# A change to a kernel

A Trainium2 kernel in Tile. Each change is traced through the code before it is run; then its result is given, and at the end why.

## The inputs

From the reference program:

~~~python
kernel_name = 'mk_seq_postln_d1_jaxref_r4_7b5d95'
~~~

The reference program's inputs, by name, type and shape:

~~~text
L0_attn_x: float32 [32, 512, 256]
L0_attn_norm1_g: float32 [256]
L0_attn_norm1_b: float32 [256]
L0_attn_in_proj_w: float32 [1024, 256]
L0_attn_conv_w: float32 [512, 1, 4]
L0_attn_conv_b: float32 [512]
L0_attn_x_proj_w: float32 [48, 512]
L0_attn_dt_proj_w: float32 [512, 16]
L0_attn_dt_proj_b: float32 [512]
L0_attn_A_log: float32 [512, 16]
L0_attn_D_param: float32 [512]
L0_attn_out_proj_w: float32 [256, 512]
L0_attn_norm2_g: float32 [256]
L0_attn_norm2_b: float32 [256]
L0_attn_mlp_w1: float32 [512, 256]
L0_attn_mlp_b1: float32 [512]
L0_attn_mlp_w2: float32 [256, 512]
L0_attn_mlp_b2: float32 [256]
L0_ffn_gate_w: float32 [8, 256]
L0_ffn_wg: float32 [8, 128, 256]
L0_ffn_wu: float32 [8, 128, 256]
L0_ffn_wd: float32 [8, 256, 128]
L0_ffn_sg: float32 [128, 256]
L0_ffn_su: float32 [128, 256]
L0_ffn_sd: float32 [256, 128]
~~~

## The kernel

This version passes the check below.

~~~python
from contextlib import ExitStack
from functools import partial
import concourse.bass as bass
import concourse.tile as tile
from concourse import mybir
from concourse.masks import make_identity
from concourse._compat import with_exitstack
F32 = mybir.dt.float32
AF = mybir.ActivationFunctionType
ALU = mybir.AluOpType
AX = mybir.AxisListType
PSUM = bass.MemoryType.PSUM
DRAM = bass.MemoryType.DRAM
P = 128
DM = 256
KM = DM // P
DI = 512
NJ = DI // P
NS = 16
R = 16
NTAP = 4
E = 8
EPS = 1e-5
_COLS = [
    ("cw", NJ * NTAP),
    ("cb", NJ),
    ("dtb", NJ),
    ("alog", NJ * NS),
    ("dp", NJ),
    ("g1", KM),
    ("b1", KM),
    ("g2", KM),
    ("b2", KM),
    ("mb1", NJ),
]
_AT = {}
_n = 0
for _name, _w in _COLS:
    _AT[_name] = (_n, _n + _w)
    _n += _w
NCOL = _n
@with_exitstack
def kernel_body(
    ctx: ExitStack,
    tc: tile.TileContext,
    x: bass.AP,
    vecs: bass.AP,
    in_w: bass.AP,
    xp_w: bass.AP,
    dt_w: bass.AP,
    out_w: bass.AP,
    m_w1: bass.AP,
    m_w2: bass.AP,
    m_b2: bass.AP,
    gate_w: bass.AP,
    w_g: bass.AP,
    w_u: bass.AP,
    w_d: bass.AP,
    out: bass.AP,
):
    nc = tc.nc
    NB, S, _ = x.shape
    NC = S // P
    const = ctx.enter_context(tc.tile_pool(name="const", bufs=1))
    xin = ctx.enter_context(tc.tile_pool(name="xin", bufs=2))
    work = ctx.enter_context(tc.tile_pool(name="work", bufs=2))
    small = ctx.enter_context(tc.tile_pool(name="small", bufs=3))
    scr = ctx.enter_context(tc.tile_pool(name="scr", bufs=2, space=DRAM))
    ps = ctx.enter_context(tc.tile_pool(name="ps", bufs=2, space=PSUM))
    vec = const.tile([P, NCOL], F32, name="vec")
    nc.sync.dma_start(vec, vecs)
    def col(name, i):
        a = _AT[name][0] + i
        return vec[:, a : a + 1]
    in_sb = const.tile([P, KM, 2 * DI], F32, name="in_sb")
    nc.sync.dma_start(in_sb, in_w.rearrange("(k p) o -> p k o", p=P))
    xp_sb = const.tile([P, NJ, R + 2 * NS], F32, name="xp_sb")
    nc.scalar.dma_start(xp_sb, xp_w.rearrange("(k p) o -> p k o", p=P))
    dt_sb = const.tile([R, DI], F32, name="dt_sb")
    nc.scalar.dma_start(dt_sb, dt_w)
    ident = const.tile([P, P], F32, name="ident")
    make_identity(nc, ident)
    powers = const.tile([P, NC], F32, name="powers")
    nc.gpsimd.memset(powers, -0.5)
    rank = const.tile([P, NC, E], F32, name="rank")
    for e in range(E):
        nc.gpsimd.memset(rank[:, :, e : e + 1], float(E - e))
    a_neg = const.tile([P, NJ * NS], F32, name="a_neg")
    lo, hi = _AT["alog"]
    nc.scalar.activation(a_neg, vec[:, lo:hi], AF.Exp)
    nc.vector.tensor_scalar_mul(a_neg, a_neg, -1.0)
    half = const.tile([P, NJ * NTAP + NJ], F32, name="half")
    nc.vector.tensor_scalar_mul(half, vec[:, : NJ * NTAP + NJ], 0.5)
    out_sb = const.tile([P, NJ, DM], F32, name="out_sb")
    w1_sb = const.tile([P, KM, 2 * DM], F32, name="w1_sb")
    w2_sb = const.tile([P, NJ, DM], F32, name="w2_sb")
    b2_sb = const.tile([P, DM], F32, name="b2_sb")
    gt_sb = const.tile([P, KM, E], F32, name="gt_sb")
    wg_sb = const.tile([P, KM, E + 1, P], F32, name="wg_sb")
    wu_sb = const.tile([P, KM, E + 1, P], F32, name="wu_sb")
    wd_sb = const.tile([P, E + 1, DM], F32, name="wd_sb")
    def load_late_weights():
        nc.scalar.dma_start(out_sb, out_w.rearrange("(k p) o -> p k o", p=P))
        nc.scalar.dma_start(w1_sb, m_w1.rearrange("(k p) o -> p k o", p=P))
        nc.scalar.dma_start(w2_sb, m_w2.rearrange("(k p) o -> p k o", p=P))
        nc.scalar.dma_start(b2_sb, m_b2.partition_broadcast(P))
        nc.scalar.dma_start(gt_sb, gate_w.rearrange("(k p) e -> p k e", p=P))
        nc.scalar.dma_start(wg_sb, w_g.rearrange("(k p) e f -> p k e f", p=P))
        nc.scalar.dma_start(wu_sb, w_u.rearrange("(k p) e f -> p k e f", p=P))
        nc.scalar.dma_start(wd_sb, w_d)
    def layernorm(src, nm):
        st = small.tile([P, NC, 6], F32, tag="st", name=f"st_{nm}")
        mv = small.tile([P, NC, 2], F32, tag="mv", name=f"mv_{nm}")
        rs = small.tile([P, NC], F32, tag="rs", name=f"rs_{nm}")
        mr = small.tile([P, NC], F32, tag="mr", name=f"mr_{nm}")
        for c in range(NC):
            nc.vector.bn_stats(st[:, c, :], src[:, c, :])
            nc.vector.bn_aggr(mv[:, c, :], st[:, c, :])
        nc.gpsimd.tensor_scalar(rs, mv[:, :, 1], EPS, 1.0, ALU.add, ALU.mult)
        nc.gpsimd.tensor_scalar(mr, mv[:, :, 0], -1.0, 1.0, ALU.mult, ALU.mult)
        nc.gpsimd.tensor_tensor(rs, rs, powers, ALU.pow)
        nc.gpsimd.tensor_tensor(mr, mr, rs, ALU.mult)
        return mr, rs
    def normalize(dst, src, mr, rs, c):
        nc.scalar.activation(
            dst, src, AF.Identity, bias=mr[:, c : c + 1], scale=rs[:, c : c + 1]
        )
    def transposed(get, nm, evacuate):
        pts = [ps.tile([P, S], F32, tag="tk", name=f"tp_{nm}_{k}") for k in range(KM)]
        for c in range(NC):
            src = get(c)
            yield
            for k in range(KM):
                nc.tensor.transpose(
                    pts[k][:, c * P : (c + 1) * P], src[:, k * P : (k + 1) * P], ident
                )
        yield
        for k in range(KM):
            evacuate(k, pts[k])
    def channels(p, w, cols, src):
        for k in range(KM):
            nc.tensor.matmul(
                p, w[:, k, cols], src[:, k, :], start=(k == 0), stop=(k == KM - 1)
            )
    def tokens(p, parts, w, c):
        for j, part in enumerate(parts):
            nc.tensor.matmul(
                p,
                part[:, c * P : (c + 1) * P],
                w[:, j, :],
                start=(j == 0),
                stop=(j == len(parts) - 1),
            )
    def front(b, got):
        xt = xin.tile([P, NC, DM], F32, tag="x", name=f"x_{b}")
        nc.sync.dma_start(xt, x[b].rearrange("(c p) d -> p c d", p=P))
        yield
        mr, rs = layernorm(xt, f"a{b}")
        yield
        xnT = work.tile([P, KM, S], F32, tag="xnT", name=f"xnT_{b}")
        def get(c):
            n = work.tile([P, DM], F32, tag="nrmA", name=f"nrmA_{b}_{c}")
            normalize(n, xt[:, c, :], mr, rs, c)
            return n
        def evac(k, src):
            nc.scalar.activation(
                xnT[:, k, :], src, AF.Identity, bias=col("b1", k), scale=col("g1", k)
            )
        yield from transposed(get, f"a{b}", evac)
        xca = work.tile([P, NJ, S], F32, tag="xc", name=f"xc_{b}")
        xcs = [xca[:, j, :] for j in range(NJ)]
        for j in range(NJ):
            pa = ps.tile([P, S], F32, tag="tk", name=f"pin_{b}_{j}")
            channels(pa, in_sb, slice(j * P, (j + 1) * P), xnT)
            yield
            xp = work.tile([P, NTAP - 1 + S], F32, tag="xpad", name=f"xpad_{b}_{j}")
            nc.gpsimd.memset(xp[:, : NTAP - 1], 0.0)
            nc.scalar.copy(xp[:, NTAP - 1 :], pa)
            w0 = j * NTAP
            nc.scalar.activation(
                pa,
                pa,
                AF.Identity,
                bias=half[:, NJ * NTAP + j : NJ * NTAP + j + 1],
                scale=half[:, w0 + NTAP - 1 : w0 + NTAP],
            )
            for i in range(NTAP - 1):
                nc.vector.scalar_tensor_tensor(
                    pa,
                    xp[:, i : i + S],
                    half[:, w0 + i : w0 + i + 1],
                    pa,
                    ALU.mult,
                    ALU.add,
                )
            yield
            th = work.tile([P, S], F32, tag="thA", name=f"thA_{b}_{j}", bufs=1)
            nc.scalar.activation(th, pa, AF.Tanh)
            yield
            nc.vector.scalar_tensor_tensor(xcs[j], th, 1.0, pa, ALU.add, ALU.mult)
        yield
        pd = ps.tile([P, S], F32, tag="tk", name=f"pdbc_{b}")
        for j in range(NJ):
            nc.tensor.matmul(
                pd[: R + 2 * NS, :],
                xp_sb[:, j, :],
                xcs[j],
                start=(j == 0),
                stop=(j == NJ - 1),
            )
        yield
        dbc = work.tile([R + 2 * NS, S], F32, tag="dbc", name=f"dbc_{b}", bufs=1)
        nc.scalar.copy(dbc, pd[: R + 2 * NS, :])
        rows = scr.tile([2, NS, S], F32, tag="rows", name=f"rows_{b}")
        nc.sync.dma_start(rows.rearrange("a n t -> (a n) t"), dbc[R : R + 2 * NS, :])
        dt = work.tile([P, NJ, S], F32, tag="dt", name=f"dt_{b}")
        dtx = work.tile([P, NJ, S], F32, tag="dtx", name=f"dtx_{b}")
        for j in range(NJ):
            pa = ps.tile([P, S], F32, tag="tk", name=f"pdt_{b}_{j}")
            nc.tensor.matmul(
                pa, dt_sb[:, j * P : (j + 1) * P], dbc[:R, :], start=True, stop=True
            )
            yield
            nc.scalar.activation(dt[:, j, :], pa, AF.Abs, bias=col("dtb", j))
            nc.vector.tensor_scalar(
                dtx[:, j, :], pa, col("dtb", j), 0.0, ALU.add, ALU.max
            )
        nc.scalar.activation(dt, dt, AF.Exp, scale=-1.0)
        nc.scalar.activation(dt, dt, AF.Ln, bias=1.0)
        yield
        for j0 in range(0, NJ, 2):
            js = slice(j0, j0 + 2)
            nc.gpsimd.tensor_tensor(dt[:, js, :], dt[:, js, :], dtx[:, js, :], ALU.add)
            nc.gpsimd.tensor_tensor(dtx[:, js, :], dt[:, js, :], xca[:, js, :], ALU.mult)
            yield
        got[b] = (xt, xnT, xcs, rows, dt, dtx)
    NG = HALF // GN
    steps = [
        (b, h, j, g)
        for b in range(NB)
        for h in range(2)
        for j in range(NJ)
        for g in range(NG)
    ]
    bcs, dxs, us = {}, {}, {}
    def ahead(b, h, j, g):
        rows, dtx = fronts[b][3], fronts[b][5]
        if j == 0:
            bc = work.tile(
                [P, 2, GN, S], F32, tag="bc", name=f"bc_{b}_{h}_{g}", bufs=NG
            )
            n0 = h * HALF + g * GN
            for a in range(2):
                nc.sync.dma_start(
                    bc[:, a, :, :], rows[a, n0 : n0 + GN, :].partition_broadcast(P)
                )
            bcs[g] = bc
        u = work.tile([P, GN, S], F32, tag="u", name=f"u_{b}_{h}_{j}_{g}", bufs=U_BUFS)
        eng, dx = (nc.gpsimd, dtx[:, j, :]) if g == 0 else (nc.vector, dxs[h, j])
        eng.tensor_tensor(
            u,
            dx.unsqueeze(1).to_broadcast([P, GN, S]),
            bcs[g][:, 0, :, :],
            ALU.mult,
        )
        us[g] = u
    def copy_dx(b, h, j):
        dx = ps.tile([P, S], F32, tag="dx", name=f"dx_{b}_{h}_{j}", bufs=1)
        nc.scalar.copy(dx, fronts[b][5][:, j, :])
        dxs[h, j] = dx
    def scan(b):
        xt, xnT, ys, rows, dt, dtx = fronts[b]
        later = []
        def summed(py, u, i):
            nc.tensor.matmul(py, ident, u, start=(i == 0), stop=(i == HALF - 1))
        def skipped(j, py):
            nc.vector.scalar_tensor_tensor(
                ys[j], ys[j], col("dp", j), py, ALU.mult, ALU.add
            )
        def gate(j):
            pz = ps.tile([P, S], F32, tag="mm", name=f"pz_{b}_{j}")
            channels(pz, in_sb, slice(DI + j * P, DI + (j + 1) * P), xnT)
            th = work.tile([P, S], F32, tag="th", name=f"thz_{b}_{j}")
            nc.scalar.activation(th, pz, AF.Tanh, scale=0.5)
            return pz, th
        def gated(j, py, pz, th):
            nc.vector.tensor_tensor(py, ys[j], py, ALU.add)
            nc.vector.scalar_tensor_tensor(th, th, 1.0, pz, ALU.add, ALU.mult)
            nc.vector.scalar_tensor_tensor(ys[j], py, 0.5, th, ALU.mult, ALU.mult)
        per = 2 * NJ * NG
        for k in range(b * per, (b + 1) * per):
            _, h, j, g = steps[k]
            u, bc = us[g], bcs[g]
            if g == 0:
                py = ps.tile([P, S], F32, tag="py", name=f"py_{b}_{h}_{j}", bufs=1)
            if k + 1 < len(steps):
                if g == NG - 1:
                    copy_dx(*steps[k + 1][:3])
                ahead(*steps[k + 1])
            for i in range(GN):
                n = h * HALF + g * GN + i
                pda = ps.tile([P, S], F32, tag="pda", name=f"pda_{b}_{j}_{n}")
                nc.scalar.activation(
                    pda,
                    dt[:, j, :],
                    AF.Exp,
                    scale=a_neg[:, j * NS + n : j * NS + n + 1],
                )
                ui = u[:, i, :]
                nc.vector.tensor_tensor_scan(ui, pda, ui, 0.0, ALU.mult, ALU.add)
            nc.gpsimd.tensor_tensor(u, u, bc[:, 1, :, :], ALU.mult)
            for i in range(GN):
                later.append(partial(summed, py, u[:, i, :], g * GN + i))
            if g == NG - 1:
                if h == 0:
                    later.append(partial(skipped, j, py))
                else:
                    later.append(partial(gated, j, py, *gate(j)))
            while len(later) > LAG:
                later.pop(0)()
            yield
        for f in later:
            f()
    def middle(b, xt, ys, got):
        h = work.tile([P, NC, DM], F32, tag="h", name=f"h_{b}", bufs=1)
        for c in range(NC):
            po = ps.tile([P, S], F32, tag="tk", name=f"po_{b}_{c}")
            tokens(po[:, :DM], ys, out_sb, c)
            yield
            nc.vector.tensor_tensor(h[:, c, :], xt[:, c, :], po[:, :DM], ALU.add)
        mr, rs = layernorm(h, f"b{b}")
        yield
        hT = work.tile([P, KM, S], F32, tag="hT", name=f"hT_{b}", bufs=1)
        def get(c):
            n = work.tile([P, DM], F32, tag="nrmB", name=f"nrmB_{b}_{c}")
            normalize(n, h[:, c, :], mr, rs, c)
            return n
        def evac(k, src):
            nc.scalar.activation(
                hT[:, k, :], src, AF.Identity, bias=col("b2", k), scale=col("g2", k)
            )
        yield from transposed(get, f"b{b}", evac)
        nc.gpsimd.tensor_tensor(h, h, xt, ALU.add)
        nc.gpsimd.tensor_tensor(
            h, h, b2_sb.unsqueeze(1).to_broadcast([P, NC, DM]), ALU.add
        )
        hid = []
        for j0 in range(0, NJ, 2):
            pms = []
            for j in range(j0, j0 + 2):
                pm = ps.tile([P, S], F32, tag="mm", name=f"pm_{b}_{j}")
                channels(pm, w1_sb, slice(j * P, (j + 1) * P), hT)
                pms.append(pm)
            yield
            for j, pm in enumerate(pms, j0):
                t = work.tile([P, S], F32, tag="hid", name=f"hid_{b}_{j}", bufs=HID_BUFS)
                nc.scalar.activation(t, pm, AF.Gelu, bias=col("mb1", j))
                hid.append(t)
        yield
        for c in range(NC):
            po = ps.tile([P, S], F32, tag="tk", name=f"pm2_{b}_{c}")
            tokens(po[:, :DM], hid, w2_sb, c)
            yield
            nc.vector.tensor_tensor(h[:, c, :], h[:, c, :], po[:, :DM], ALU.add)
        got[b] = h
    def route(b, pg):
        wide = [P, NC, E]
        n = NC * E
        def tl(nm, shape):
            return small.tile(shape, F32, tag=nm, name=f"{nm}_{b}", bufs=2)
        def spread(t):
            return t.unsqueeze(2).to_broadcast(wide)
        logit, ex, sc, left, oh = [
            pg[:, i * n : (i + 1) * n].rearrange("p (c e) -> p c e", e=E)
            for i in range(5)
        ]
        m = tl("m", [P, NC])
        s = tl("s", wide)
        nc.vector.tensor_reduce(m, logit, AX.X, ALU.max)
        nc.vector.tensor_tensor(s, logit, spread(m), ALU.subtract)
        nc.scalar.activation(ex, s, AF.Exp)
        yield
        nc.vector.tensor_reduce(m, ex, AX.X, ALU.add)
        nc.vector.reciprocal(m, m)
        nc.vector.tensor_tensor(sc, ex, spread(m), ALU.mult)
        one = tl("one", wide)
        for v in (sc, left):
            nc.vector.tensor_reduce(m, v, AX.X, ALU.max)
            nc.vector.tensor_tensor(oh, v, spread(m), ALU.is_equal)
            nc.vector.tensor_tensor(oh, oh, rank, ALU.mult)
            nc.vector.tensor_reduce(m, oh, AX.X, ALU.max)
            if v is sc:
                nc.vector.tensor_tensor(one, oh, spread(m), ALU.is_equal)
                nc.vector.scalar_tensor_tensor(left, one, -2.0, sc, ALU.mult, ALU.add)
            else:
                nc.vector.tensor_tensor(oh, oh, spread(m), ALU.is_equal)
            yield
        cw = tl("cwt", wide)
        nc.vector.tensor_tensor(one, one, oh, ALU.add)
        nc.vector.tensor_tensor(cw, one, sc, ALU.mult)
        return cw
    def back(b, h):
        mr, rs = layernorm(h, f"c{b}")
        yield
        acc = work.tile([P, NC, DM], F32, tag="acc", name=f"acc_{b}", bufs=1)
        x1T = work.tile([P, KM, S], F32, tag="x1T", name=f"x1T_{b}", bufs=1)
        def get(c):
            normalize(acc[:, c, :], h[:, c, :], mr, rs, c)
            return acc[:, c, :]
        yield from transposed(
            get, f"c{b}", lambda k, src: nc.scalar.copy(x1T[:, k, :], src)
        )
        yield
        pg = ps.tile([P, S], F32, tag="tk", name=f"pg_{b}")
        for c in range(NC):
            for k in range(KM):
                nc.tensor.matmul(
                    pg[:, c * E : (c + 1) * E],
                    x1T[:, k, c * P : (c + 1) * P],
                    gt_sb[:, k, :],
                    start=(k == 0),
                    stop=(k == KM - 1),
                )
        yield
        cw = yield from route(b, pg)
        def down(e, t, cs):
            pos = []
            for c in cs:
                po = ps.tile([P, S], F32, tag="tk", name=f"pd_{b}_{e}_{c}")
                tokens(po[:, :DM], [t], wd_sb[:, e : e + 1, :], c)
                pos.append(po)
            return e, cs, pos
        def add(e, cs, pos):
            for c, po in zip(cs, pos):
                a, p = acc[:, c, :], po[:, :DM]
                if e == E:
                    nc.vector.tensor_tensor(a, a, p, ALU.add)
                else:
                    nc.vector.scalar_tensor_tensor(
                        a, p, cw[:, c, e : e + 1], a, ALU.mult, ALU.add
                    )
        prev = None
        for e in [E, *range(E), None]:
            if e is not None:
                pg = ps.tile([P, S], F32, tag="mm", name=f"pg_{b}_{e}")
                pu = ps.tile([P, S], F32, tag="mm", name=f"pu_{b}_{e}")
                channels(pg, wg_sb[:, :, e, :], slice(0, P), x1T)
                channels(pu, wu_sb[:, :, e, :], slice(0, P), x1T)
            sums = down(*prev, range(0, NC // 2)) if prev else None
            yield
            if e is not None:
                th = work.tile([P, S], F32, tag="th", name=f"the_{b}_{e}")
                nc.scalar.activation(th, pg, AF.Tanh, scale=0.5)
            if sums:
                add(*sums)
                sums = down(*prev, range(NC // 2, NC))
            yield
            if e is not None:
                t = work.tile([P, S], F32, tag="hid", name=f"he_{b}_{e}", bufs=HID_BUFS)
                nc.vector.scalar_tensor_tensor(th, th, 1.0, pg, ALU.add, ALU.mult)
                nc.vector.scalar_tensor_tensor(t, pu, 0.5, th, ALU.mult, ALU.mult)
                prev = (e, t)
            if sums:
                add(*sums)
            yield
        mr, rs = layernorm(acc, f"d{b}")
        yield
        for c in range(NC):
            normalize(acc[:, c, :], acc[:, c, :], mr, rs, c)
        nc.sync.dma_start(out[b].rearrange("(c p) d -> p c d", p=P), acc)
    fronts, mids = {}, {}
    def finish(b, xt, ys):
        yield from middle(b, xt, ys, mids)
        if b + 2 < NB:
            yield from front(b + 2, fronts)
        yield from back(b, mids.pop(b))
    def run(units):
        for _ in units:
            pass
    run(front(0, fronts))
    load_late_weights()
    copy_dx(0, 0, 0)
    ahead(*steps[0])
    fill, n_fill = (front(1, fronts), N_FRONT) if NB > 1 else (iter(()), 0)
    for b in range(NB):
        given = 0
        for i, _ in enumerate(scan(b), 1):
            while given * (2 * NJ * NG - 2) < i * n_fill:
                next(fill, None)
                given += 1
        run(fill)
        fill, n_fill = finish(b, fronts[b][0], fronts[b][2]), N_FINISH
    run(fill)
GN = 2
HALF = NS // 2
LAG = 4
N_FRONT = 29
N_FINISH = 87
U_BUFS = 4
HID_BUFS = 4
_OUTS = [((32, 512, 256), "float32")]
def kernel(**inputs):
    import numpy as _np
    import concourse.bacc as _bacc
    import concourse.tile as _tile
    from concourse import mybir as _mybir
    from concourse.bass_utils import run_bass_kernel_spmd as _run
    a = {k[3:]: _np.asarray(v) for k, v in inputs.items()}
    def columns(v, w):
        v = v.reshape(-1, P, w)
        return v.transpose(1, 0, 2).reshape(P, -1)
    vecs = _np.concatenate(
        [
            columns(a["attn_conv_w"], NTAP),
            columns(a["attn_conv_b"], 1),
            columns(a["attn_dt_proj_b"], 1),
            columns(a["attn_A_log"], NS),
            columns(a["attn_D_param"], 1),
            columns(a["attn_norm1_g"], 1),
            columns(a["attn_norm1_b"], 1),
            columns(a["attn_norm2_g"], 1),
            columns(a["attn_norm2_b"], 1),
            columns(a["attn_mlp_b1"], 1),
        ],
        axis=1,
    )
    def experts(routed, shared):
        w = _np.concatenate([a[routed], a[shared][None]], axis=0)
        return w.transpose(2, 0, 1)
    feeds = [
        ("x", a["attn_x"]),
        ("vecs", vecs),
        ("in_w", a["attn_in_proj_w"].T),
        ("xp_w", a["attn_x_proj_w"].T),
        ("dt_w", a["attn_dt_proj_w"].T),
        ("out_w", a["attn_out_proj_w"].T),
        ("m_w1", a["attn_mlp_w1"].T),
        ("m_w2", a["attn_mlp_w2"].T),
        ("m_b2", a["attn_mlp_b2"]),
        ("gate_w", a["ffn_gate_w"].T),
        ("w_g", experts("ffn_wg", "ffn_sg")),
        ("w_u", experts("ffn_wu", "ffn_su")),
        ("w_d", experts("ffn_wd", "ffn_sd")),
    ]
    nc = _bacc.Bacc("TRN2", target_bir_lowering=False, num_devices=1)
    arrays, args = {}, []
    for name, v in feeds:
        v = _np.ascontiguousarray(v)
        arrays[f"in_{name}_dram"] = v
        args.append(
            nc.dram_tensor(
                f"in_{name}_dram", v.shape, _mybir.dt.from_np(v.dtype), kind="ExternalInput"
            ).ap()
        )
    for i, (shape, dtype) in enumerate(_OUTS):
        dt = _mybir.dt.from_np(_np.dtype(dtype))
        args.append(nc.dram_tensor(f"out_{i}_dram", shape, dt, kind="ExternalOutput").ap())
    with _tile.TileContext(nc) as tc:
        kernel_body(tc, *args)
    r = _run(nc, [arrays], core_ids=[0])
    got = tuple(r.results[0][f"out_{i}_dram"] for i in range(len(_OUTS)))
    return got[0]
~~~

## The check

Each version is built for the chip and then run in the instruction-level simulator with its race detector on. The run must end, and the outputs must be finite and agree with the reference within bounds. A version can fail by a data race, a semaphore race, a deadlock, NaN or inf, wrong values, a read of memory that it has not written, or a refusal by the build. The simulator fills memory that was never written with NaN and refuses most reads of bytes that still belong to an earlier tile. Tile gives a tile its slot at its first write; tiles of one tag take their slots in the order in which the code first writes them, while other ready work may be reordered; a deadlock over slots is found when the kernel is built.

## Change 1, to the kernel above

~~~diff
--- before.py
+++ after.py
@@ -21,11 +21,14 @@
 NTAP = 4
 E = 8
 EPS = 1e-5
+ND = P // NS
+W = 4
+NQ = P // (W * ND)
 _COLS = [
     ("cw", NJ * NTAP),
     ("cb", NJ),
     ("dtb", NJ),
-    ("alog", NJ * NS),
+    ("alog", NJ * NQ * W),
     ("dp", NJ),
     ("g1", KM),
     ("b1", KM),
@@ -85,12 +88,37 @@
     rank = const.tile([P, NC, E], F32, name="rank")
     for e in range(E):
         nc.gpsimd.memset(rank[:, :, e : e + 1], float(E - e))
-    a_neg = const.tile([P, NJ * NS], F32, name="a_neg")
+    a_neg = const.tile([P, NJ * NQ * W], F32, name="a_neg")
     lo, hi = _AT["alog"]
     nc.scalar.activation(a_neg, vec[:, lo:hi], AF.Exp)
     nc.vector.tensor_scalar_mul(a_neg, a_neg, -1.0)
     half = const.tile([P, NJ * NTAP + NJ], F32, name="half")
     nc.vector.tensor_scalar_mul(half, vec[:, : NJ * NTAP + NJ], 0.5)
+    spread = const.tile([R + 2 * NS, 2, P], F32, name="spread")
+    for a in range(2):
+        n0 = R + a * NS
+        nc.vector.tensor_copy(
+            spread[:, a, :].rearrange("p (n d) -> p n d", d=ND),
+            ident[: R + 2 * NS, n0 : n0 + NS].unsqueeze(2).to_broadcast(
+                [R + 2 * NS, NS, ND]
+            ),
+        )
+    gather = const.tile([P, NQ, NQ * ND], F32, name="gather")
+    nc.gpsimd.memset(gather, 0.0)
+    for q in range(NQ):
+        nc.vector.tensor_reduce(
+            gather[:, q, q * ND : (q + 1) * ND],
+            ident.rearrange("p (n d) -> p d n", d=ND),
+            AX.X,
+            ALU.add,
+        )
+    skip = const.tile([P, NJ, P], F32, name="skip")
+    for j in range(NJ):
+        nc.vector.tensor_scalar_mul(
+            skip[:, j, :].rearrange("p (w q d) -> p w q d", w=W, q=NQ),
+            ident.rearrange("p (q d w) -> p w q d", w=W, q=NQ),
+            col("dp", j),
+        )
     out_sb = const.tile([P, NJ, DM], F32, name="out_sb")
     w1_sb = const.tile([P, KM, 2 * DM], F32, name="w1_sb")
     w2_sb = const.tile([P, NJ, DM], F32, name="w2_sb")
@@ -159,7 +187,7 @@
         yield
         xnT = work.tile([P, KM, S], F32, tag="xnT", name=f"xnT_{b}")
         def get(c):
-            n = work.tile([P, DM], F32, tag="nrmA", name=f"nrmA_{b}_{c}")
+            n = work.tile([P, DM], F32, tag="nrm", name=f"nrmA_{b}_{c}")
             normalize(n, xt[:, c, :], mr, rs, c)
             return n
         def evac(k, src):
@@ -211,10 +239,18 @@
         yield
         dbc = work.tile([R + 2 * NS, S], F32, tag="dbc", name=f"dbc_{b}", bufs=1)
         nc.scalar.copy(dbc, pd[: R + 2 * NS, :])
-        rows = scr.tile([2, NS, S], F32, tag="rows", name=f"rows_{b}")
-        nc.sync.dma_start(rows.rearrange("a n t -> (a n) t"), dbc[R : R + 2 * NS, :])
-        dt = work.tile([P, NJ, S], F32, tag="dt", name=f"dt_{b}")
-        dtx = work.tile([P, NJ, S], F32, tag="dtx", name=f"dtx_{b}")
+        bcr = []
+        for a in range(2):
+            pb = ps.tile([P, S], F32, tag="tk", name=f"pbc_{b}_{a}")
+            nc.tensor.matmul(pb, spread[:, a, :], dbc, start=True, stop=True)
+            t = work.tile([P, S], F32, tag=f"bc{a}", name=f"bc{a}_{b}")
+            nc.scalar.copy(t, pb)
+            bcr.append(t)
+        yield
+        dt = work.tile([P, NJ, S], F32, tag="dt", name=f"dt_{b}", bufs=1)
+        dtx = work.tile([P, NJ, S], F32, tag="dtx", name=f"dtx_{b}", bufs=1)
+        sdt = scr.tile([NJ, P, S], F32, tag="sdt", name=f"sdt_{b}")
+        sdx = scr.tile([NJ, P, S], F32, tag="sdx", name=f"sdx_{b}")
         for j in range(NJ):
             pa = ps.tile([P, S], F32, tag="tk", name=f"pdt_{b}_{j}")
             nc.tensor.matmul(
@@ -231,52 +267,70 @@
         for j0 in range(0, NJ, 2):
             js = slice(j0, j0 + 2)
             nc.gpsimd.tensor_tensor(dt[:, js, :], dt[:, js, :], dtx[:, js, :], ALU.add)
+            nc.sync.dma_start(sdt[js].rearrange("j p t -> p j t"), dt[:, js, :])
             nc.gpsimd.tensor_tensor(dtx[:, js, :], dt[:, js, :], xca[:, js, :], ALU.mult)
-            yield
-        got[b] = (xt, xnT, xcs, rows, dt, dtx)
-    NG = HALF // GN
+            nc.sync.dma_start(sdx[js].rearrange("j p t -> p j t"), dtx[:, js, :])
+            yield
+        got[b] = (xt, xnT, xcs, bcr, sdt, sdx)
     steps = [
-        (b, h, j, g)
+        (b, j, q, w)
         for b in range(NB)
-        for h in range(2)
         for j in range(NJ)
-        for g in range(NG)
+        for q in range(NQ)
+        for w in range(0, W, WS)
     ]
-    bcs, dxs, us = {}, {}, {}
-    def ahead(b, h, j, g):
-        rows, dtx = fronts[b][3], fronts[b][5]
-        if j == 0:
-            bc = work.tile(
-                [P, 2, GN, S], F32, tag="bc", name=f"bc_{b}_{h}_{g}", bufs=NG
-            )
-            n0 = h * HALF + g * GN
-            for a in range(2):
-                nc.sync.dma_start(
-                    bc[:, a, :, :], rows[a, n0 : n0 + GN, :].partition_broadcast(P)
+    dtrs, us, breps = {}, {}, {}
+    def load(k):
+        b, j, q, w = steps[k]
+        _, _, _, _, sdt, sdx = fronts[b]
+        for tag, src, into, bufs in (
+            ("dtr", sdt, dtrs, DT_BUFS),
+            ("u", sdx, us, U_BUFS),
+        ):
+            t = work.tile([P, WS, S], F32, tag=tag, name=f"{tag}_{b}_{j}_{q}_{w}", bufs=bufs)
+            rows = src[j, q * W * ND : (q + 1) * W * ND, :]
+            nc.sync.dma_start(
+                t.rearrange("(n d) w t -> n d w t", d=ND),
+                rows.rearrange("(d w) t -> d w t", w=W)[:, w : w + WS, :]
+                .unsqueeze(0)
+                .to_broadcast([NS, ND, WS, S]),
+            )
+            into[k] = t
+    def by_pool(k):
+        return steps[k][2] == 0
+    def times_b(k):
+        b = steps[k][0]
+        if by_pool(k):
+            eng, rep = nc.gpsimd, fronts[b][3][0]
+        else:
+            if b not in breps:
+                breps[b] = ps.tile([P, S], F32, tag="brep", name=f"brep_{b}", bufs=1)
+                nc.scalar.copy(breps[b], fronts[b][3][0])
+            eng, rep = nc.vector, breps[b]
+        u = us[k]
+        eng.tensor_tensor(u, u, rep.unsqueeze(1).to_broadcast([P, WS, S]), ALU.mult)
+    def ahead(k):
+        if k + N_LOAD < len(steps):
+            load(k + N_LOAD)
+        if k + 1 < len(steps) and by_pool(k + 1):
+            times_b(k + 1)
+        if k < len(steps) and not by_pool(k):
+            times_b(k)
+    def scan(b):
+        xt, xnT, ys, bcr, _, _ = fronts[b]
+        later = []
+        def skipped(j, py):
+            nc.tensor.matmul(py, skip[:, j, :], ys[j], start=True, stop=False)
+        def summed(q, py, tiles):
+            n = NQ * ND
+            for w, u in enumerate(tiles):
+                nc.tensor.matmul(
+                    py[w * n : (w + 1) * n, :],
+                    gather[:, q, :],
+                    u,
+                    start=False,
+                    stop=(q == NQ - 1),
                 )
-            bcs[g] = bc
-        u = work.tile([P, GN, S], F32, tag="u", name=f"u_{b}_{h}_{j}_{g}", bufs=U_BUFS)
-        eng, dx = (nc.gpsimd, dtx[:, j, :]) if g == 0 else (nc.vector, dxs[h, j])
-        eng.tensor_tensor(
-            u,
-            dx.unsqueeze(1).to_broadcast([P, GN, S]),
-            bcs[g][:, 0, :, :],
-            ALU.mult,
-        )
-        us[g] = u
-    def copy_dx(b, h, j):
-        dx = ps.tile([P, S], F32, tag="dx", name=f"dx_{b}_{h}_{j}", bufs=1)
-        nc.scalar.copy(dx, fronts[b][5][:, j, :])
-        dxs[h, j] = dx
-    def scan(b):
-        xt, xnT, ys, rows, dt, dtx = fronts[b]
-        later = []
-        def summed(py, u, i):
-            nc.tensor.matmul(py, ident, u, start=(i == 0), stop=(i == HALF - 1))
-        def skipped(j, py):
-            nc.vector.scalar_tensor_tensor(
-                ys[j], ys[j], col("dp", j), py, ALU.mult, ALU.add
-            )
         def gate(j):
             pz = ps.tile([P, S], F32, tag="mm", name=f"pz_{b}_{j}")
             channels(pz, in_sb, slice(DI + j * P, DI + (j + 1) * P), xnT)
@@ -284,40 +338,36 @@
             nc.scalar.activation(th, pz, AF.Tanh, scale=0.5)
             return pz, th
         def gated(j, py, pz, th):
-            nc.vector.tensor_tensor(py, ys[j], py, ALU.add)
             nc.vector.scalar_tensor_tensor(th, th, 1.0, pz, ALU.add, ALU.mult)
             nc.vector.scalar_tensor_tensor(ys[j], py, 0.5, th, ALU.mult, ALU.mult)
-        per = 2 * NJ * NG
+        per = len(steps) // NB
+        tiles = []
         for k in range(b * per, (b + 1) * per):
-            _, h, j, g = steps[k]
-            u, bc = us[g], bcs[g]
-            if g == 0:
-                py = ps.tile([P, S], F32, tag="py", name=f"py_{b}_{h}_{j}", bufs=1)
-            if k + 1 < len(steps):
-                if g == NG - 1:
-                    copy_dx(*steps[k + 1][:3])
-                ahead(*steps[k + 1])
-            for i in range(GN):
-                n = h * HALF + g * GN + i
-                pda = ps.tile([P, S], F32, tag="pda", name=f"pda_{b}_{j}_{n}")
+            _, j, q, w0 = steps[k]
+            u, dtr = us.pop(k), dtrs.pop(k)
+            if q == 0 and w0 == 0:
+                py = ps.tile([P, S], F32, tag="py", name=f"py_{b}_{j}", bufs=1)
+                later.append(partial(skipped, j, py))
+            ahead(k + 1)
+            for w in range(WS):
+                pda = ps.tile([P, S], F32, tag="pda", name=f"pda_{b}_{j}_{q}_{w0 + w}")
+                i = (j * NQ + q) * W + w0 + w
                 nc.scalar.activation(
-                    pda,
-                    dt[:, j, :],
-                    AF.Exp,
-                    scale=a_neg[:, j * NS + n : j * NS + n + 1],
+                    pda, dtr[:, w, :], AF.Exp, scale=a_neg[:, i : i + 1]
                 )
-                ui = u[:, i, :]
-                nc.vector.tensor_tensor_scan(ui, pda, ui, 0.0, ALU.mult, ALU.add)
-            nc.gpsimd.tensor_tensor(u, u, bc[:, 1, :, :], ALU.mult)
-            for i in range(GN):
-                later.append(partial(summed, py, u[:, i, :], g * GN + i))
-            if g == NG - 1:
-                if h == 0:
-                    later.append(partial(skipped, j, py))
-                else:
+                uw = u[:, w, :]
+                nc.vector.tensor_tensor_scan(uw, pda, uw, 0.0, ALU.mult, ALU.add)
+                tiles.append(uw)
+            nc.gpsimd.tensor_tensor(
+                u, u, bcr[1].unsqueeze(1).to_broadcast([P, WS, S]), ALU.mult
+            )
+            if len(tiles) == W:
+                later.append(partial(summed, q, py, tiles))
+                tiles = []
+                if q == NQ - 1:
                     later.append(partial(gated, j, py, *gate(j)))
-            while len(later) > LAG:
-                later.pop(0)()
+                while len(later) > LAG:
+                    later.pop(0)()
             yield
         for f in later:
             f()
@@ -332,7 +382,7 @@
         yield
         hT = work.tile([P, KM, S], F32, tag="hT", name=f"hT_{b}", bufs=1)
         def get(c):
-            n = work.tile([P, DM], F32, tag="nrmB", name=f"nrmB_{b}_{c}")
+            n = work.tile([P, DM], F32, tag="nrm", name=f"nrmB_{b}_{c}")
             normalize(n, h[:, c, :], mr, rs, c)
             return n
         def evac(k, src):
@@ -479,24 +529,27 @@
             pass
     run(front(0, fronts))
     load_late_weights()
-    copy_dx(0, 0, 0)
-    ahead(*steps[0])
-    fill, n_fill = (front(1, fronts), N_FRONT) if NB > 1 else (iter(()), 0)
+    for k in range(N_LOAD):
+        load(k)
+    times_b(0)
+    ahead(0)
+    fill, n_fill = (front(1, fronts), 2 * N_FRONT) if NB > 1 else (iter(()), 0)
     for b in range(NB):
         given = 0
         for i, _ in enumerate(scan(b), 1):
-            while given * (2 * NJ * NG - 2) < i * n_fill:
+            while given * (len(steps) // NB - 2) < i * n_fill:
                 next(fill, None)
                 given += 1
         run(fill)
         fill, n_fill = finish(b, fronts[b][0], fronts[b][2]), N_FINISH
     run(fill)
-GN = 2
-HALF = NS // 2
-LAG = 4
-N_FRONT = 29
-N_FINISH = 87
-U_BUFS = 4
+LAG = 1
+WS = 2
+N_LOAD = 3
+N_FRONT = 30
+N_FINISH = 88
+DT_BUFS = 5
+U_BUFS = 9
 HID_BUFS = 4
 _OUTS = [((32, 512, 256), "float32")]
 def kernel(**inputs):
@@ -509,12 +562,18 @@
     def columns(v, w):
         v = v.reshape(-1, P, w)
         return v.transpose(1, 0, 2).reshape(P, -1)
+    def states(v):
+        v = v.reshape(NJ, NQ, ND, W, NS)
+        return v.transpose(4, 2, 0, 1, 3).reshape(P, -1)
+    o = _np.arange(DI).reshape(NJ, NQ, ND, W).transpose(0, 3, 1, 2).reshape(-1)
+    in_w = a["attn_in_proj_w"]
+    in_w = _np.concatenate([in_w[:DI], in_w[DI:][o]], axis=0)
     vecs = _np.concatenate(
         [
             columns(a["attn_conv_w"], NTAP),
             columns(a["attn_conv_b"], 1),
             columns(a["attn_dt_proj_b"], 1),
-            columns(a["attn_A_log"], NS),
+            states(a["attn_A_log"]),
             columns(a["attn_D_param"], 1),
             columns(a["attn_norm1_g"], 1),
             columns(a["attn_norm1_b"], 1),
@@ -530,10 +589,10 @@
     feeds = [
         ("x", a["attn_x"]),
         ("vecs", vecs),
-        ("in_w", a["attn_in_proj_w"].T),
+        ("in_w", in_w.T),
         ("xp_w", a["attn_x_proj_w"].T),
         ("dt_w", a["attn_dt_proj_w"].T),
-        ("out_w", a["attn_out_proj_w"].T),
+        ("out_w", a["attn_out_proj_w"].T[o]),
         ("m_w1", a["attn_mlp_w1"].T),
         ("m_w2", a["attn_mlp_w2"].T),
         ("m_b2", a["attn_mlp_b2"]),
~~~

### Trace

1. The diff in order.
   - Constants: ND=8, W=4, NQ=4; `alog` keeps 64 columns.
   - New const tiles `spread`, `gather`, `skip`.
   - `nrmA` and `nrmB` become one tag `nrm` (2 slots).
   - `front`: `rows` goes; `bc0`/`bc1` (2 slots each), DRAM `sdt`/`sdx`, one slot each for `dt`/`dtx`, one more yield.
   - `ahead`/`copy_dx` become `load`, `times_b`, `ahead`; tags `dtr` (5), `u` (9), PSUM `brep` replaces `dx`.
   - `scan`: partitions now hold (state, channel); `skipped` and `summed` are matmuls into `py`; LAG=1.
   - Driver counts change. Host: `states`, and order `o` for the z columns and the `out_w` rows.

2. Does the state layout agree everywhere? `states` puts channel j*128+q*32+d*4+w on partition n*8+d, column (j*4+q)*4+w. The scan uses `i = (j * NQ + q) * W + w0 + w`, the same column. `load` takes rows q*32..q*32+31, split `(d w)`, and copies d to partition n*8+d for all 16 n. With j=0, q=1, w=2, d=3, all three name channel 46.

3. B and C rows: `spread[p, n*8+d] = ident[p, n0+n]`, with n0=16 then 32, so `pb[n*8+d]` is `dbc[n0+n]`. K=48 and N=512 fill one bank legally. `bcr[0]` is B and `bcr[1]` is C, as their uses require.

4. `gather`: the reduce over n of `ident` gives 1 where p%8==d, placed in columns q*8..q*8+7; the rest is the gpsimd zero. `summed` writes [32,512] at partitions 0, 32, 64 and 96. So py row w*32+q*8+d holds channel q*32+d*4+w. `skip` maps input (q d w) to output (w q d) with the dp scale, the same rows. `o` orders j, w, q, d, so pz and out_w agree with py.

5. Could the accumulation lose its start? `skipped` is the sole `start=True`, covers 128 partitions and 512 columns, and sets every bit. Later `start=False` matmuls add; for other q the zero columns add 0. The Trainium skill's PSUM page says a `first_mm` clears the bank's `has_written` bits over the written quadrants, and that matmuls complete in program order. No second start arrives in that bank before `gated`. All row tiles are the same (K=128), so the row-tile collision case is absent. Every quadrant gets `stop` at q=3.

6. Run `later`. j=0, k=0: [skipped]. k=1: summed(0) is appended, skipped is popped. k=3: summed(0) is popped. k=7: summed(3) and gated are appended, summed(2) and summed(3) popped, gated left. k=8: skipped(1) is appended, with no pop because `len(tiles)` is 2. k=9: gated(0) and skipped(1) are popped in order. `py` with one slot is thus first written again after gated(0) has been traced.

7. Do `us` and `dtrs` exist before use? The prologue loads 0,1,2, multiplies 0, and `ahead(0)` loads 3 and multiplies 1. Step k calls `ahead(k+1)`: loads k+4, multiplies k+2 if q=0, and k+1 if q>0. At k=1, tile 2 is multiplied on vector; at k=6, tiles 8 (pool) and 7 (vector); at k=7, tile 9. Each tile is multiplied once. At the last step both bounds stop the calls.

8. Slots. At odd k, u tiles k-3..k+4 are live, 8 of 9. At even k they are k-2..k+4, 7. dtr: k..k+4, 5 of 5; the load of k+4 takes the slot of k-1, whose Exp instructions are already traced. No cycle there.

9. Does `fronts[b+1]` exist at step 28, which loads into the next batch? Front yields 2+5+12+1+1+1+4+1+2=29, so 30 nexts finish it. For b=0, 56 nexts precede step 28. For later b, 83 nexts precede it; middle has 17 yields, so the front is done at next 47. `breps[b]` is made at q=1 of its batch, after the last q=3 multiply of the previous batch.

10. Does a held `pz` with `pg`,`pu` in the two `mm` slots deadlock? `pu` waits for the release of pz, which follows gated(j). Gated depends on pz, thz, py and summed(3), all traced earlier, and on nothing in `pu`; it is ready work and can go ahead. `nrm` is used by middle then front in one generator, so its users are sequential.

11. Reuse of `dt`, `dtx`: their readers are now the DMAs to `sdt`/`sdx`, and the next front's first write follows in the tile's dependencies. `sdt` of batch b+2 is written after scan(b). Loads from DRAM read pool tiles, so Tile orders them after the stores. `xcs[j]` is read by `skip` before `gated` overwrites it.

12. PSUM: tk 2, mm 2, pda 2, py 1, brep 1 = 8 banks. SBUF per partition in bytes: const 57056, xin 8192, work 145472 (u 36864, dtr 20480, bc0+bc1 8192, dt+dtx 16384, xc 16384, the rest 47168), small about 1408. The sum is 212128, against 208 KiB = 212992; 864 are left. It fits, tightly; any constants of the builder that are not printed must be small.

13. Operands: vector `times_b` has one PSUM input (`brep`); gpsimd reads SBUF only. `gated` has one PSUM input per instruction. `skip`'s views have three free dimensions. All legal.

14. The load's destination is `t.rearrange("(n d) w t -> n d w t", d=ND)`: dim 0 steps 8 partitions, dim 1 steps one. The Trainium skill's DMA rules say such an SBUF-side pattern builds and runs, but on silicon the later dim is applied inside the partition's row. On the chip that would leave partitions unfilled. The check is the simulator; read flat, partition*row+element, the pattern names all 128 partitions exactly once, and the source's 16x8x1024 matches it. Which reading the simulator takes is not printed. This stays open: the per-partition reading would leave NaN in u and dtr.

15. Weighing: layouts, accumulation, slots, counts and space all close. The riskiest new access is the load's split partition dimension, met at the first `load(0)`; the flat pattern of `t.rearrange(...)` against `.to_broadcast([NS, ND, WS, S])` covers the tile. The forecast is a pass, with that access as the main doubt, and failing it a read of unwritten memory.

Verdict before the run: it passes the check (chance of passing: 72 in 100).

### Result

The version deadlocked.

~~~text
DeadlockException: Deadlock detected!
Tile pz_31_1_32175 (needed by I-32176, InstMatmult from kernel.py::170) is waiting for a slot of tag 'mm' of pool 'ps' (bufs=2); all of that tag's slots are held by pg_30_4_32153, pu_30_4_32154.
Tile py_31_2_32211 (needed by I-32260, InstMatmult from kernel.py::323) is waiting for a slot of tag 'py' of pool 'ps' (bufs=1); all of that tag's slots are held by py_31_1_31922.
Tile u_31_3_0_2_32372 (needed by I-32373, InstDMACopy from kernel.py::292) is waiting for a slot of tag 'u' of pool 'work' (bufs=9); all of that tag's slots are held by u_31_2_0_0_32063, u_31_2_0_2_32098, u_31_2_1_0_32137, u_31_2_1_2_32165, u_31_2_2_0_32214, u_31_2_2_2_32248, u_31_2_3_0_32286, u_31_2_3_2_32315, u_31_3_0_0_32355.
Tile pda_31_3_1_0_32456 (needed by I-32457, InstActivation from kernel.py::355) is waiting for a slot of tag 'pda' of pool 'ps' (bufs=2); all of that tag's slots are held by pda_31_3_0_2_32441, pda_31_3_0_3_32444.
Tile dtr_31_3_3_2_32463 (needed by I-32464, InstDMACopy from kernel.py::292) is waiting for a slot of tag 'dtr' of pool 'work' (bufs=5); all of that tag's slots are held by dtr_31_3_1_0_32386, dtr_31_3_1_2_32399, dtr_31_3_2_0_32425, dtr_31_3_2_2_32436, dtr_31_3_3_0_32451.
If the tiles on a line above must be live at the same time, raise bufs= for their tag or give some of them another tag.
  line 617, in kernel: with _tile.TileContext(nc) as tc:
~~~

## Trying a fix

The root is the `mm` line: `pz_31_1` waits for a slot held by `pg_30_4` and `pu_30_4`. Before the gate at step 15 of scan 31, `given` reaches ceil(15*88/30) = 44. With no `front`, `finish(30)` spends 17 yields in `middle` and 11 before the expert loop; the 16th in it follows `pu_30_4` and precedes `the_30_4`. So `gate(1)` is traced between. Tag `th` then orders `thz_31_1` before `the_30_4`; `thz_31_1` needs `pz_31_1`, whose slot needs the Tanh into `the_30_4`. `py_31_1` waits for `gated(1)`; the other lines follow. The change's step count and N_FINISH set this phase. The two users need separate `th` orders; one slot each suffices and keeps the space. Retuning the count would leave the cycle possible. The Gelu tiles use `hid`, and `front` uses `thA`, so neither repeats the slip.

~~~diff
--- before.py
+++ after.py
@@ -335,5 +335,5 @@
             pz = ps.tile([P, S], F32, tag="mm", name=f"pz_{b}_{j}")
             channels(pz, in_sb, slice(DI + j * P, DI + (j + 1) * P), xnT)
-            th = work.tile([P, S], F32, tag="th", name=f"thz_{b}_{j}")
+            th = work.tile([P, S], F32, tag="thz", name=f"thz_{b}_{j}", bufs=1)
             nc.scalar.activation(th, pz, AF.Tanh, scale=0.5)
             return pz, th
@@ -500,5 +500,5 @@
             yield
             if e is not None:
-                th = work.tile([P, S], F32, tag="th", name=f"the_{b}_{e}")
+                th = work.tile([P, S], F32, tag="th", name=f"the_{b}_{e}", bufs=1)
                 nc.scalar.activation(th, pg, AF.Tanh, scale=0.5)
             if sums:
~~~

`the_30_4` can now be written without waiting for `thz_31_1`, so `pg_30_4` and `pu_30_4` retire and `pz_31_1` gets its slot. One slot each is enough: `gated(j)` is traced before the next gate, and each expert finishes its `th` before the next Tanh. Two slots of 2048 bytes remain two, so the space total is unchanged. The main doubt is the load's split partition dimension, which the deadlock kept from being run. Chance of passing: 82 in 100.

The patched version was refused by the build.

~~~text
ValueError: I-269: the build refuses the DMA traced at kernel.py:292. Dim 1 of its destination access pattern on dtr_0_0_0_0_268, [[8192, 16], [1024, 8], [1, 1024]] ([step, count] in elements), steps 1 partition, but only dim 0's step may select partitions of SB. Step partitions in dim 0 only: reorder the other side of the copy instead, or issue one DMA for each step of dim 1.
  line 619, in kernel: r = _run(nc, [arrays], core_ids=[0])
~~~

### A second try, on top of the first

The first try's cause held: the slot deadlock is gone, and a fault that it hid now shows. Step 14 of the trace had left it open. The refused DMA is the first of `load(0)`, into `dtr_0_0_0_0_268`: `t.rearrange("(n d) w t -> n d w t", d=ND)` gives [8192, 16] for n, eight partitions of 1024 elements apart, and [1024, 8] for d, one partition apart. Only dim 0 may select partitions. The source repeats a channel over n with step 0, so on the source side n and d cannot merge into one dim of 128. One DMA per d leaves n in dim 0; with n outside, 16 would be needed. For d the source rows start at q*W*ND + d*W + w, WS rows in all. The loop serves `u` and `sdx` through the same line. No other printed DMA splits SBUF partitions.

~~~diff
--- before.py
+++ after.py
@@ -289,11 +289,10 @@
         ):
             t = work.tile([P, WS, S], F32, tag=tag, name=f"{tag}_{b}_{j}_{q}_{w}", bufs=bufs)
-            rows = src[j, q * W * ND : (q + 1) * W * ND, :]
-            nc.sync.dma_start(
-                t.rearrange("(n d) w t -> n d w t", d=ND),
-                rows.rearrange("(d w) t -> d w t", w=W)[:, w : w + WS, :]
-                .unsqueeze(0)
-                .to_broadcast([NS, ND, WS, S]),
-            )
+            td = t.rearrange("(n d) w t -> n d w t", d=ND)
+            for d in range(ND):
+                r0 = q * W * ND + d * W + w
+                nc.sync.dma_start(
+                    td[:, d, :, :], src[j, r0 : r0 + WS, :].partition_broadcast(NS)
+                )
             into[k] = t
     def by_pool(k):
~~~

Each destination becomes 16 partitions stepping by 8 in dim 0 and 1024 contiguous elements; eight of them cover all 128 partitions once, with the same channels as before. Tile sizes and the order of first writes stay. The risks are the eightfold count of load DMAs, strided partitions in the written-byte tracking, and faults in the matmul accumulation or the values that no run has reached yet. Chance of passing: 76 in 100.

The patched version passed the check.

The pass confirms that separate tags for `thz` and `the` end the slot deadlock and that eight DMAs per loaded tile, each stepping partitions only in dim 0, are accepted with correct values; the patched version was not run on a chip. It cures both faults. It gives up the second slot for each kind of `th` tile and the single DMA per loaded tile. The pass does not prove that one slot each was needed. The first try was wrong to name the change's step count and `N_FINISH` as what sets the phase: a batch has 32 steps before and after the change, and with the old 87 the count at step 15 is again ceil(15*87/30) = 44. What moved is the place of the gates, from steps 19, 23, 27 and 31 to steps 7, 15, 23 and 31.

## Why change 1 failed

Tiles of one tag are first written in code order, a rule that the check's text states; the message shows the `mm` holders, and the `th` edge comes from that rule. Before the change, phase alone protected these lines: the gates met `finish` before its expert loop, after a Tanh, in the empty `None` round or when it was spent.

The second fault falls under the Trainium skill's DMA rules: on the SBUF side only dim 0 selects partitions.

On a chip. The build stops while the instructions are being ordered, so no program exists and nothing reaches a chip.

The trace in hindsight. Step 10 went wrong. It asked only whether `pu` could wait for `pz`, and said that gated depends "on nothing in `pu`". The reverse was not tried. Gated does depend on the release of an expert tile, through the slot of `pz`, so it was not "ready work", and step 15's claim that the slots close fell with it. Step 8's "No cycle there" covered only `u` and `dtr`.

Step 9 counted yields for batches with a front; `finish(30)`, the last one run beside a scan, with 17+42=59 yields, was left uncounted. Setting 44 nexts against 29+3·5 would have shown the landing.

The kernel before the change has the same shared tag. Its gates follow 19, 23, 27 and 31 yields, with 56, 67, 79 and 90 nexts. With a front, rounds begin at 57+3r, so 67 and 79 land after a Tanh. In batch 31, 56 is the `None` round.

Step 14 quoted the right rule and left open whether the check would apply it. The build does: it refused the split pattern once the deadlock was gone. The flat reading, on which step 15 leaned for its pass, never came into play, and neither did the read of unwritten memory that it expected in case of failure. The patched version names one partition step per DMA.

To carry over. When a change moves the points at which two interleaved generators write tiles of shared tags, compute where each meets the other, including the last batch with its shorter fill. At each meeting, check that no tile needed to free one tag's slots shares a tag with, and is first written after, a tile whose first write waits for those slots. Treat an SBUF-side DMA pattern that steps partitions outside dim 0 as a fault, not as a doubt, unless it is a destination walked through a DGE shape register.
